# A change to a kernel

A Trainium2 kernel in Tile. Each change is traced through the code before it is run; then its result is given, and at the end why.

## The inputs

The reference program's inputs, by name, type and shape:

~~~text
x: float32 [32, 256, 256]
ctx_1024: float32 [32, 256, 256]
mask_1x1xSxS2_ik0: int32 [1, 1, 256, 256]
L0_attn_Wqa: float32 [256, 64]
L0_attn_Wqb: float32 [64, 256]
L0_attn_Wkva: float32 [256, 32]
L0_attn_Wkvb: float32 [32, 128]
L0_attn_Wout: float32 [256, 256]
L0_attn_bout: float32 [256]
L0_xattn_wq: float32 [256, 256]
L0_xattn_bq: float32 [256]
L0_xattn_wk: float32 [256, 256]
L0_xattn_bk: float32 [256]
L0_xattn_wv: float32 [256, 256]
L0_xattn_bv: float32 [256]
L0_xattn_wo: float32 [256, 256]
L0_xattn_bo: float32 [256]
L0_ffn_w1: float32 [1024, 256]
L0_ffn_b1: float32 [1024]
L0_ffn_w2: float32 [256, 1024]
L0_ffn_b2: float32 [256]
~~~

## The kernel

This version passes the check below.

~~~python
from contextlib import ExitStack
import numpy as np
import concourse.bass as bass
import concourse.tile as tile
from concourse import mybir
from concourse.masks import make_identity
from concourse._compat import with_exitstack
F32 = mybir.dt.float32
F32R = mybir.dt.float32r
BF16 = mybir.dt.bfloat16
F16 = mybir.dt.float16
F8 = mybir.dt.float8e4
I32 = mybir.dt.int32
AF = mybir.ActivationFunctionType
ALU = mybir.AluOpType
AX = mybir.AxisListType
PSUM = bass.MemoryType.PSUM
B, S, E = 32, 256, 256
H, KVH, D = 16, 4, 16
QL, KVL, FF = 64, 32, 1024
P = 128
G = 4
HB = 32
TOK = 2 * S
NI = B * S // TOK
NT = TOK // P
EC = E // P
FC = FF // P
SCALE = D ** -0.5
NEG_CAUSAL = -1.0e30
NEG_MASK = -float(2 ** 32)
HIGHEST = 3.0e38
NO_CAP = float(2 ** 100)
EPS = 1e-5
@with_exitstack
def decoder_layer(
    ctx: ExitStack,
    tc: tile.TileContext,
    x, ctxT, mask,
    w_a, w_q, w_k, w_v, w_out, b_out,
    x_wq, x_bq, x_wk, x_bk, x_wv, x_bv, x_wo, x_bo,
    f_w1, f_b1, f_w2, f_b2,
    cossin, ones2, low, sel,
    out,
):
    nc = tc.nc
    const = ctx.enter_context(tc.tile_pool(name="const", bufs=1))
    act = ctx.enter_context(tc.tile_pool(name="act", bufs=2))
    sm = ctx.enter_context(tc.tile_pool(name="sm", bufs=2))
    p_sc = ctx.enter_context(tc.tile_pool(name="p_sc", bufs=3, space=PSUM))
    p_mm = ctx.enter_context(tc.tile_pool(name="p_mm", bufs=2, space=PSUM))
    def mm_bank(name):
        return p_mm.tile([P, 512], F32, tag="mm", name=name)
    def two_banks(name):
        return p_sc.tile([P, 2, 512], F32, tag="sc", name=name)
    def fetch(t, src):
        nc.sync.dma_start(out=t, in_=src)
        return t
    def load(name, src):
        return fetch(const.tile(list(src.shape), src.dtype, name=name), src)
    def load_x(i):
        xt = act.tile([P, NT, E], F32, tag="x", name=f"x_{i}", bufs=5)
        return fetch(xt, x[i * TOK : (i + 1) * TOK, :].rearrange("(t p) e -> p t e", p=P))
    def load_ctx(i):
        ct = act.tile([P, EC, TOK], F32, tag="ctxT", name=f"ctxT_{i}", bufs=1)
        return fetch(ct, ctxT[:, i * TOK : (i + 1) * TOK].rearrange("(c p) t -> p c t", p=P))
    half = const.tile([P, NT], F32, name="half")
    nc.vector.memset(half, -0.5)
    ident = const.tile([P, P], F32, name="ident")
    make_identity(nc, ident)
    first = load_x(0)
    wa_sb = load("wa_sb", w_a)
    bout_sb = load("bout_sb", b_out)
    wk_f = fetch(sm.tile([P, 2, E], F32, tag="hl", name="wk_f"), w_k)
    wq_f = fetch(sm.tile([P, 2, E], F32, tag="hl", name="wq_f"), w_q)
    cs_sb = load("cs_sb", cossin)
    wv_f = fetch(sm.tile([P, KVH * D], F32, tag="ms", name="wv_f"), w_v)
    low_sb = load("low_sb", low)
    ones2_f = fetch(sm.tile([P, P], F32, tag="ms", name="ones2_f"), ones2)
    sel_f = fetch(act.tile([4 * H, 4, P], F32, tag="oT", name="sel_f"), sel)
    wk_s = const.tile([P, 2, E], F32R, name="wk_s")
    wq_s = [const.tile([P, 2, E], F32R, name=f"wq_{h}") for h in "hl"]
    wv_s = const.tile([P, KVH * D], F32R, name="wv_s")
    ones2_sb = const.tile([P, P], F32R, name="ones2_sb")
    sel_sb = const.tile([4 * H, 4, P], F32R, name="sel_sb")
    causal_qk = const.tile([P, 2, S], BF16, name="causal_qk")
    mb_qk = const.tile([P, 2, S], BF16, name="mb_qk")
    cap_kq = const.tile([P, 2, S], F32, name="cap_kq")
    keep = const.tile([P, S], F32, name="keep")
    w2_q = const.tile([P, FC, E], F8, name="w2_q")
    b2_q = const.tile([P, E], F16, name="b2_q")
    def latent_weights():
        nc.scalar.copy(wq_s[0], wq_f)
        nc.gpsimd.tensor_tensor(wq_s[1], wq_f, wq_s[0].bitcast(F32), ALU.subtract)
        for w, f in ((wk_s, wk_f), (wv_s, wv_f)):
            hi = sm.tile(list(f.shape), F32R, tag="t", name="hi_w")
            nc.scalar.copy(hi, f)
            nc.vector.scalar_tensor_tensor(w, hi.bitcast(F32), low_sb, f, ALU.mult, ALU.add)
    def score_constants():
        nc.vector.tensor_copy(ones2_sb, ones2_f)
        nc.gpsimd.tensor_copy(sel_sb, sel_f)
        tri_f = sm.tile([P, 2, S], F32, tag="t", name="tri_f")
        nc.gpsimd.memset(tri_f, 0.0)
        for c in range(2):
            nc.gpsimd.affine_select(
                out=tri_f[:, c, :], in_=tri_f[:, c, :], compare_op=ALU.is_ge, fill=NEG_CAUSAL,
                base=c * P, pattern=[[-1, S]], channel_multiplier=1,
            )
        nc.vector.tensor_copy(causal_qk, tri_f)
    def striped(name, shape, n, column):
        tiles = []
        for i in range(n):
            t = const.tile(shape, F32, name=f"{name}_{i}")
            nc.gpsimd.memset(t, 0.0)
            if column is not None:
                nc.gpsimd.memset(t[:, :, :, column : column + 1], 1.0)
            tiles.append(t)
        return tiles
    maxima = striped("maxima", [P, 2, 4, HB], 3, None)
    v_self = striped("v_self", [P, NT, KVH, HB], 1, 1)[0]
    v_cross = striped("v_cross", [P, NT, H, HB], 1, 1)[0]
    mask_t = act.tile([P, 2, 2, S], F32, tag="xn", name="mask_t")
    mask_sb = mask_t[:, 0].bitcast(I32)
    w2_f = [
        act.tile([P, FC // 2, E], F32, tag=tag, name=f"w2_f{h}", bufs=1)
        for h, tag in enumerate(("hq", "xnF"))
    ]
    b2_f = sm.tile([P, E], F32, tag="y16", name="b2_f")
    later = {}
    for name, src in (
        ("xwk", x_wk), ("xbk", x_bk), ("xwv", x_wv), ("xbv", x_bv), ("wout", w_out),
        ("xwq", x_wq), ("xbq", x_bq), ("xwo", x_wo), ("xbo", x_bo), ("w1", f_w1), ("b1", f_b1),
    ):
        later[name] = (const.tile(list(src.shape), src.dtype, name=f"{name}_sb"), src)
    xwk_sb, xbk_sb, xwv_sb, xbv_sb, wout_sb, xwq_sb, xbq_sb, xwo_sb, xbo_sb, w1_sb, b1_sb = (
        t for t, _ in later.values()
    )
    def fetch_later(*names):
        for n in names:
            fetch(*later[n])
    def fetch_mask():
        fetch(mask_sb, mask.rearrange("(c p) k -> p c k", p=P))
    def fetch_w2(h):
        fetch(w2_f[h], f_w2[:, h * FC // 2 : (h + 1) * FC // 2, :])
        if h == 1:
            fetch(b2_f, f_b2)
    def cross_mask():
        masked = mask_t[:, 1]
        nc.vector.tensor_scalar(masked, mask_sb, 0.0, None, ALU.is_equal)
        allm = sm.tile([P, 2], F32, tag="ve", name="allm")
        nc.vector.tensor_reduce(allm, masked, AX.X, ALU.min)
        keep_c = sm.tile([P, 2], F32, tag="ve", name="keep_c")
        nc.vector.tensor_scalar(keep_c, allm, -1.0, 1.0, ALU.mult, ALU.add)
        keep_t = act.tile([P, 3, P], F32, tag="oT", name="keep_t")
        nc.vector.memset(keep_t[:, 2], 1.0)
        for c in range(2):
            nc.vector.tensor_scalar(
                masked[:, c, :], masked[:, c, :], keep_c[:, c : c + 1], NEG_MASK,
                ALU.mult, ALU.mult,
            )
            nc.vector.tensor_scalar(
                keep_t[:, c], keep_t[:, 2], keep_c[:, c : c + 1], None, ALU.mult
            )
        nc.vector.tensor_copy(mb_qk, masked)
        return masked, keep_t
    def cross_mask_rows(masked):
        ps = mm_bank("ps_mb")
        for kc in range(2):
            for qc in range(2):
                nc.tensor.transpose(
                    ps[:, kc * S + qc * P : kc * S + (qc + 1) * P],
                    masked[:, qc, kc * P : (kc + 1) * P], ident,
                )
        nc.vector.tensor_scalar(
            cap_kq.rearrange("p c q -> p (c q)"), ps, NO_CAP / -NEG_MASK, NO_CAP, ALU.mult, ALU.add
        )
    def kept_rows(keep_t):
        ps = mm_bank("ps_keep")
        for c in range(2):
            nc.tensor.matmul(
                ps[:, c * P : (c + 1) * P], keep_t[:, c], ident, start=True, stop=True
            )
        nc.vector.tensor_copy(keep, ps[:, :S])
    def values_bias():
        rows = act.tile([P, 3, P], F32, tag="oT", name="bias_rows")
        nc.vector.memset(rows[:, 2], 1.0)
        ps = mm_bank("ps_bias")
        for c in range(EC):
            nc.vector.tensor_scalar(rows[:, c], rows[:, 2], xbv_sb[:, c : c + 1], None, ALU.mult)
            nc.tensor.matmul(
                ps[:, :E], rows[:, c], xwo_sb[:, c, :], start=(c == 0), stop=(c == EC - 1)
            )
        nc.vector.tensor_tensor(xbo_sb, ps[:, :E], xbo_sb, ALU.add)
    def quantized(h):
        nc.vector.tensor_copy(
            w2_q[:, h * FC // 2 : (h + 1) * FC // 2, :], w2_f[h], saturate=False
        )
        if h == 1:
            nc.vector.tensor_copy(b2_q, b2_f)
    class Norm:
        def __init__(self, xin, name):
            self.x, self.name = xin, name
            self.stats = sm.tile([P, NT, 6], F32, tag="stats", name=f"stats_{name}")
            self.mv = sm.tile([P, NT, 2], F32, tag="mv", name=f"mv_{name}")
            self.ve = sm.tile([P, NT], F32, tag="ve", name=f"ve_{name}")
            self.rstd = sm.tile([P, NT], F32, tag="rstd", name=f"rstd_{name}")
            self.shift = sm.tile([P, NT], F32, tag="shift", name=f"shift_{name}")
            self.xn = act.tile([P, NT, E], F32, tag="xn", name=f"xn_{name}")
        def moments(self, t2):
            two = slice(2 * t2, 2 * t2 + 2)
            for t in range(2 * t2, 2 * t2 + 2):
                nc.vector.bn_stats(self.stats[:, t, :], self.x[:, t, :])
                nc.vector.bn_aggr(self.mv[:, t, :], self.stats[:, t, :])
            nc.gpsimd.tensor_scalar(self.ve[:, two], self.mv[:, two, 1], EPS, None, ALU.add)
            nc.gpsimd.tensor_tensor(self.rstd[:, two], self.ve[:, two], half[:, two], ALU.pow)
            nc.gpsimd.tensor_scalar(self.ve[:, two], self.mv[:, two, 0], -1.0, None, ALU.mult)
            nc.gpsimd.tensor_tensor(self.shift[:, two], self.ve[:, two], self.rstd[:, two], ALU.mult)
        def scaled(self, t2, row):
            two = slice(2 * t2, 2 * t2 + 2)
            for t in range(2 * t2, 2 * t2 + 2):
                nc.scalar.activation(
                    self.xn[:, t, :], self.x[:, t, :], AF.Identity,
                    bias=self.shift[:, t : t + 1], scale=self.rstd[:, t : t + 1],
                )
            if row is not None:
                nc.gpsimd.tensor_tensor(
                    self.x[:, two, :], self.x[:, two, :],
                    row.unsqueeze(1).to_broadcast([P, 2, E]), ALU.add,
                )
    def transposed(xn, xnT, c, name):
        ps = mm_bank(f"ps_T_{name}_{c}")
        for t in range(NT):
            nc.tensor.transpose(ps[:, t * P : (t + 1) * P], xn[:, t, c * P : (c + 1) * P], ident)
        nc.scalar.copy(xnT[:, c, :], ps)
    def spread(job, t, part, e):
        queue = nc.scalar if job.first and e == 1 else nc.sync
        queue.dma_start(out=t, in_=part[e * 64 : (e + 1) * 64])
    def queries(job, c, hl):
        for e in range(2):
            g = 2 * c + e
            t = act.tile([P, TOK], F32R, tag=f"q{g}{job.set}", name=f"q{g}_{job.name}", bufs=1)
            rows = t.bitcast(F32).rearrange("(r s) t -> s r t", s=2)
            for s in range(2):
                spread(job, rows[s], hl[:, s, :].bitcast(F32), e)
            job.q[g] = t
    def keys(job, c, hl):
        for e in range(2):
            g = 2 * c + e
            t = act.tile([P, 2, TOK], F32R, tag=f"k{g}{job.set}", name=f"k{g}_{job.name}", bufs=1)
            rows = t.bitcast(F32).rearrange("(r s) h t -> s r h t", s=2)
            for s in range(2):
                spread(job, rows[s], hl.bitcast(F32), e)
            job.k[g] = [t[:, h, :] for h in range(2)]
    def halves(name):
        return sm.tile([P, 2, TOK], F32R, tag="hl", name=f"hl_{name}")
    def split(name, r):
        hl = halves(name)
        nc.scalar.copy(hl[:, 0, :], r)
        nc.gpsimd.tensor_tensor(hl[:, 1, :], r, hl[:, 0, :].bitcast(F32), ALU.subtract)
        return hl
    def rope(name, parts, a, b, r):
        ps = mm_bank(f"ps_r_{name}")
        for m in range(2):
            for n, w in enumerate(parts):
                nc.tensor.matmul(
                    ps[:, m * S : (m + 1) * S], w[:, m, :], a[:, b * S : (b + 1) * S],
                    start=(n == 0), stop=(n == len(parts) - 1),
                )
        t = sm.tile([P, 2, S], F32, tag="t", name=f"t_{name}")
        nc.vector.tensor_tensor(t, ps.rearrange("p (m s) -> p m s", m=2), cs_sb, ALU.mult)
        nc.gpsimd.tensor_tensor(r[:, b * S : (b + 1) * S], t[:, 0, :], t[:, 1, :], ALU.add)
    def dense_pair(ps, t2, lhs, w, chunks):
        for t in range(2):
            for c in range(chunks):
                o = (2 * t2 + t) * P
                nc.tensor.matmul(
                    ps[:, t * E : (t + 1) * E], lhs[:, c, o : o + P], w[:, c, :],
                    start=(c == 0), stop=(c == chunks - 1),
                )
    class Job:
        def __init__(self, name, n, causal):
            self.name, self.set, self.causal, self.first = name, n % 2, causal, n == 0
            self.q, self.k = {}, {}
            self.num = {}
            self.mx, self.nmT, self.wT = {}, {}, {}
    units = [(g, b) for g in range(G) for b in range(2)]
    turn = [0]
    def row_max(job, u):
        g, b = units[u]
        mx = maxima[turn[0] % len(maxima)]
        turn[0] += 1
        pts = [two_banks(f"s1_{job.name}_{u}_{hp}") for hp in range(2)]
        for c in range(2):
            w = (c + 1) * P if job.causal else S
            for n, k_ in enumerate(job.k[g]):
                for j in range(4):
                    r = j * HB
                    nc.tensor.matmul(
                        pts[j // 2][:, j % 2, c * S : c * S + w],
                        job.q[g][r : r + HB, b * S + c * P : b * S + (c + 1) * P],
                        k_[r : r + HB, b * S : b * S + w],
                        start=(c == 0 and n == 0), stop=(c == 1 and n == 1),
                    )
        m = sm.tile([P, 2, 4], F32, tag="m", name=f"m_{job.name}_{u}")
        for j in range(4):
            if j == 2:
                catch_up()
            for c in range(2):
                w = (c + 1) * P if job.causal else S
                ms = sm.tile([P, S], F32, tag="ms", name=f"ms_{job.name}_{u}_{j}_{c}")
                nc.vector.tensor_tensor_reduce(
                    ms[:, :w], pts[j // 2][:, j % 2, c * S : c * S + w],
                    (causal_qk if job.causal else mb_qk)[:, c, :w],
                    -1.0, HIGHEST, ALU.add, ALU.min, m[:, c, j : j + 1],
                )
        nc.gpsimd.tensor_copy(mx.bitcast(F32R)[:, :, :, 0], m)
        nc.gpsimd.tensor_tensor(mx[:, :, :, 1], m, mx[:, :, :, 0], ALU.subtract)
        job.mx[u] = mx
    def max_rows(job, u):
        mx = job.mx.pop(u)
        ps = mm_bank(f"ps_max_{job.name}_{u}")
        for c in range(2):
            nc.tensor.transpose(
                ps[:, c * P : (c + 1) * P], mx[:, c].rearrange("p j r -> p (j r)"), ident
            )
        nmT = sm.tile([P, S], F32R, tag="nmT", name=f"nmT_{job.name}_{u}")
        nc.scalar.copy(nmT, ps[:, :S])
        job.nmT[u] = nmT
    waiting = []
    def capped(wT):
        cap = cap_kq.rearrange("p c q -> p (c q)").unsqueeze(1).to_broadcast([P, 2, 2 * S])
        nc.vector.tensor_tensor(wT, wT, cap, ALU.min)
    def catch_up():
        while waiting:
            capped(waiting.pop(0))
    def weigh(job, u):
        g, b = units[u]
        nmT = job.nmT.pop(u)
        pts = [two_banks(f"s2_{job.name}_{u}_{hp}") for hp in range(2)]
        for c in range(2):
            q0 = c * P if job.causal else 0
            kc = slice(b * S + c * P, b * S + (c + 1) * P)
            for n in range(3):
                for j in range(4):
                    r = j * HB
                    nc.tensor.matmul(
                        pts[j // 2][:, j % 2, c * S : c * S + S - q0],
                        job.k[g][n][r : r + HB, kc] if n < 2 else ones2_sb[r : r + HB, :],
                        job.q[g][r : r + HB, b * S + q0 : (b + 1) * S]
                        if n < 2 else nmT[r : r + HB, q0:S],
                        start=(c == 0 and n == 0), stop=(c == 1 and n == 2),
                    )
        job.wT[u] = pts
    def exponential(job, u, hp):
        n = S + P if job.causal else 2 * S
        for pt in [job.wT[u][hp]]:
            wT = sm.tile([P, 2, 2 * S], F32, tag=f"wT{hp}", name=f"wT_{job.name}_{u}_{hp}")
            nc.scalar.activation(wT[:, :, :n], pt[:, :, :n], AF.Exp, scale=SCALE)
            if job.causal:
                for jj in range(2):
                    o = wT[:, jj, :].rearrange("p (c x) -> p c x", c=4)[:, ::2, :]
                    nc.gpsimd.affine_select(
                        out=o, in_=o, compare_op=ALU.is_ge, fill=0.0, base=0,
                        pattern=[[0, 2], [1, P]], channel_multiplier=-1,
                    )
            elif hp == 0:
                capped(wT)
            else:
                waiting.append(wT)
            job.wT[u][hp] = wT
    def values(job, u):
        g, b = units[u]
        av = mm_bank(f"av_{job.name}_{u}")
        wTs = job.wT.pop(u)
        for c in range(2):
            q0 = c * P if job.causal else 0
            for j in range(4):
                head = g if job.causal else 4 * g + j
                nc.tensor.matmul(
                    av[j * HB : (j + 1) * HB, q0:S],
                    job.v[:, 2 * b + c, head, :],
                    wTs[j // 2][:, j % 2, c * S : c * S + S - q0],
                    start=(c == 0), stop=(c == 1),
                )
        if b == 0:
            job.num[g] = sm.tile([P, TOK], F32, tag="num", name=f"num_{job.name}_{g}", bufs=3)
        nc.scalar.copy(job.num[g][:, b * S : (b + 1) * S], av[:, :S])
        if b == 1:
            gather(job, g, job.num.pop(g))
    def gather(job, g, num):
        if g == 0:
            job.oT = act.tile([P, EC, TOK], F32, tag="oT", name=f"oT_{job.name}")
            job.den = sm.tile([2 * H, S], F32, tag="den", name=f"den_{job.name}")
        for b in range(2):
            nc.sync.dma_start(
                out=job.den[b * H + 4 * g : b * H + 4 * g + 4, :],
                in_=num[1::HB, b * S : (b + 1) * S],
            )
        nc.sync.dma_start(
            out=job.oT[g % 2 * 64 : g % 2 * 64 + 64, g // 2, :],
            in_=num.rearrange("(r s) t -> s r t", s=2)[0],
        )
    def invert(job):
        job.rec_f = sm.tile([2 * H, S], F32, tag="rec", name=f"rec_{job.name}", bufs=1)
        nc.vector.reciprocal(job.rec_f, job.den)
    def rounded(job):
        job.rec = sm.tile([4 * H, S], F32R, tag="rechl", name=f"rechl_{job.name}", bufs=1)
        hi = job.rec[: 2 * H]
        nc.scalar.copy(hi, job.rec_f)
        nc.gpsimd.tensor_tensor(job.rec[2 * H :], job.rec_f, hi.bitcast(F32), ALU.subtract)
    def divide(job, c):
        ps = mm_bank(f"ps_d_{job.name}_{c}")
        for b in range(2):
            nc.tensor.matmul(
                ps[:, b * S : (b + 1) * S], sel_sb[:, 2 * c + b, :], job.rec,
                start=True, stop=True,
            )
        nc.vector.tensor_tensor(job.oT[:, c, :], ps, job.oT[:, c, :], ALU.mult)
    jobs, steps = [], []
    order = [("a", 0), ("a", 1)]
    for i in range(NI - 2):
        order += [("x", i), ("a", i + 2)]
    order += [("x", NI - 2), ("x", NI - 1)]
    where = {}
    for n, (kind, i) in enumerate(order):
        job = Job(f"{kind}{i}", n, kind == "a")
        where[kind, i] = (8 * n, job)
        steps += [(job, u) for u in range(8)]
    places = {}
    def at(pos, fn, rank=0):
        places.setdefault(round(2 * pos), []).append((rank, fn))
    def entries(i):
        s0, ja = where["a", i]
        c0, jx = where["x", i]
        st = {}
        tight = i in (0, NI - 1)
        def load():
            st["x"] = first if i == 0 else load_x(i)
        def ln(name, t2, pos, gap):
            def moments():
                if t2 == 0:
                    st["norm"] = Norm(st["x"], f"{name}{i}")
                st["norm"].moments(t2)
            def scaled():
                st["norm"].scaled(t2, {"a": bout_sb, "x": xbo_sb, "f": None}[name])
            at(pos, moments, 1)
            at(pos + gap, scaled, 1)
        def tr(name):
            def run():
                tag = "xnF" if name == "f" else "xnT"
                st["xnT"] = act.tile([P, EC, TOK], F32, tag=tag, name=f"xnT_{name}{i}", bufs=1)
                for c in range(EC):
                    transposed(st["norm"].xn, st["xnT"], c, f"{name}{i}")
            return run
        def lat():
            ps = mm_bank(f"ps_lat_{i}")
            for c in range(EC):
                nc.tensor.matmul(
                    ps[: QL + KVL, :], wa_sb[:, c, :], st["xnT"][:, c, :],
                    start=(c == 0), stop=(c == EC - 1),
                )
            hl = halves(f"lat_{i}")
            n = QL + KVL
            nc.scalar.copy(hl[:n, 0, :], ps[:n])
            nc.vector.tensor_tensor(hl[:n, 1, :], ps[:n], hl[:n, 0, :].bitcast(F32), ALU.subtract)
            hl = hl.bitcast(F32)
            st["lq"] = sm.tile([P, TOK], F32R, tag="lq", name=f"lq_{i}", bufs=1)
            st["lk"] = sm.tile([P, TOK], F32R, tag="lk", name=f"lk_{i}", bufs=1)
            for s in range(4):
                nc.sync.dma_start(
                    out=st["lk"].bitcast(F32)[s * KVL : (s + 1) * KVL], in_=hl[QL:n, s % 2, :]
                )
            for s in range(2):
                nc.sync.dma_start(
                    out=st["lq"].bitcast(F32)[s * QL : (s + 1) * QL], in_=hl[:QL, s, :]
                )
        def rotated(kind, c, pos):
            def run():
                r = st[kind, c] = sm.tile([P, TOK], F32, tag="r", name=f"r{kind}_{i}_{c}")
                parts = [w[:, :, c * P : (c + 1) * P] for w in (wq_s if kind == "q" else [wk_s])]
                for b in range(2):
                    rope(f"{kind}{i}_{c}_{b}", parts, st["l" + kind], b, r)
            def behind():
                (keys if kind == "k" else queries)(ja, c, split(f"{kind}{i}_{c}", st[kind, c]))
            at(pos, run)
            at(pos + 0.5, behind, 1)
        def value():
            ja.v = v_self
            ps = mm_bank(f"ps_v_{i}")
            for t in range(NT):
                nc.tensor.matmul(
                    ps[:, t * KVH * D : (t + 1) * KVH * D],
                    st["lk"][:, t * P : (t + 1) * P], wv_s, start=True, stop=True,
                )
            nc.scalar.copy(
                ja.v[:, :, :, 0::2],
                ps[:, : NT * KVH * D].rearrange("p (t h d) -> p t h d", t=NT, h=KVH),
            )
        def out_proj(job, w, t2):
            def run():
                ps = mm_bank(f"ps_o_{job.name}_{t2}")
                dense_pair(ps, t2, job.oT, w, EC)
                y = st["x"][:, 2 * t2 : 2 * t2 + 2, :].rearrange("p t e -> p (t e)")
                nc.vector.tensor_tensor(y, ps, y, ALU.add)
            return run
        def ctx_in():
            st["ctx"] = load_ctx(i)
        def xkey(c):
            def run():
                ps = mm_bank(f"ps_xk_{i}_{c}")
                for k in range(EC):
                    nc.tensor.matmul(
                        ps, xwk_sb[:, k, c * P : (c + 1) * P], st["ctx"][:, k, :],
                        start=(k == 0), stop=(k == EC - 1),
                    )
                hl = halves(f"xk{i}_{c}")
                b = xbk_sb[:, c : c + 1]
                nc.scalar.activation(hl[:, 0, :], ps, AF.Identity, bias=b)
                nc.vector.scalar_tensor_tensor(
                    hl[:, 1, :], ps, b, hl[:, 0, :].bitcast(F32), ALU.add, ALU.subtract
                )
                keys(jx, c, hl)
            return run
        def xvalue(t2):
            def run():
                jx.v = v_cross
                ps = mm_bank(f"ps_xv_{i}_{t2}")
                dense_pair(ps, t2, st["ctx"], xwv_sb, EC)
                for t in range(2):
                    nc.scalar.copy(
                        jx.v[:, 2 * t2 + t, :, 0::2],
                        ps[:, t * E : (t + 1) * E].rearrange("p (h d) -> p h d", h=H),
                    )
            return run
        def xquery(c, pos):
            def run():
                ps = mm_bank(f"ps_xq_{i}_{c}")
                for k in range(EC):
                    nc.tensor.matmul(
                        ps, xwq_sb[:, k, c * P : (c + 1) * P], st["xnT"][:, k, :],
                        start=(k == 0), stop=(k == EC - 1),
                    )
                r = sm.tile([P, TOK], F32, tag="r", name=f"rx_{i}_{c}")
                nc.vector.scalar_tensor_tensor(
                    r.rearrange("p (b s) -> p b s", b=2),
                    ps.rearrange("p (b s) -> p b s", b=2), xbq_sb[:, c : c + 1],
                    keep.unsqueeze(1).to_broadcast([P, 2, S]), ALU.add, ALU.mult,
                )
                st["x", c] = r
            at(pos, run)
            at(pos + 0.5, lambda: queries(jx, c, split(f"xq{i}_{c}", st["x", c])), 1)
        def hidden(f):
            def run():
                if f == 0:
                    st["hq"] = act.tile([P, FC, TOK], F8, tag="hq", name=f"hq_{i}", bufs=1)
                ps = mm_bank(f"ps_h_{i}_{f}")
                for c in range(EC):
                    nc.tensor.matmul(
                        ps, w1_sb[:, c, f * P : (f + 1) * P], st["xnT"][:, c, :],
                        start=(c == 0), stop=(c == EC - 1),
                    )
                nc.scalar.activation(
                    st["hq"][:, f, :], ps, AF.Relu, bias=b1_sb[:, f : f + 1], saturate=False
                )
            return run
        def final(t2, pos):
            def run():
                ps = mm_bank(f"ps_y_{i}_{t2}")
                dense_pair(ps, t2, st["hq"], w2_q, FC)
                y16 = sm.tile([P, 2, E], F16, tag="y16", name=f"y16_{i}_{t2}")
                nc.vector.tensor_tensor(
                    y16, ps.rearrange("p (t e) -> p t e", t=2),
                    b2_q.unsqueeze(1).to_broadcast([P, 2, E]), ALU.add,
                )
                y = st["x"][:, 2 * t2 : 2 * t2 + 2, :]
                nc.gpsimd.tensor_tensor(y, y, y16, ALU.add)
            def store():
                o = i * TOK + 2 * t2 * P
                nc.sync.dma_start(
                    out=out[o : o + 2 * P, :].rearrange("(t p) e -> p t e", p=P),
                    in_=st["x"][:, 2 * t2 : 2 * t2 + 2, :],
                )
            at(pos, run)
            at(pos + 0.5, store, 1)
        if i == 0:
            p = dict(load=-16, ln=-14, gap=0.5, tr=-12, lat=-11, k0=-9, q0=-8, k1=0.5, q1=1.5, v=2.5)
        elif i == 1:
            p = dict(load=-12, ln=-0.5, gap=1, tr=2, lat=3, k0=4.5, q0=5.5, k1=6.5, q1=7.5, v=10.5)
            p = {k: v if k == "gap" else v - 8 for k, v in p.items()}
        elif i == 2:
            p = dict(load=-16, ln=-14.5, gap=1, tr=-8, lat=-7, k0=-5.5, q0=-4.5, k1=-3.5, q1=-2.5, v=0.5)
        else:
            p = dict(load=-16, ln=-14.5, gap=1, tr=-11, lat=-10, k0=-7.5, q0=-6.5, k1=-5.5, q1=-4.5, v=0.5)
        at(s0 + p["load"], load)
        for t2 in range(2):
            ln("a", t2, s0 + p["ln"] + t2 * p["gap"], p["gap"])
        at(s0 + p["tr"], tr("a"))
        at(s0 + p["lat"], lat)
        for c in range(EC):
            for kind in "kq":
                rotated(kind, c, s0 + p[f"{kind}{c}"])
        at(s0 + p["v"], value)
        if i in (0, NI - 1):
            p = dict(inv=11.5, div=12.5, o=13, gap=0.5, tr=14.5, q0=15, q1=15.5, k0=10.5, k1=11.5)
        else:
            p = dict(inv=12.5, div=13.5, o=14.5, gap=1, tr=17, q0=17.5, q1=19.5, k0=16, k1=19)
        at(s0 + p["inv"], lambda: invert(ja), 1)
        at(s0 + p["inv"] + 0.5, lambda: rounded(ja), 1)
        p.update(
            {NI - 1: dict(ctx=-8.5, v0=2.5, v1=2.5)}.get(i, dict(ctx=-12, v0=-4, v1=-1))
        )
        p.update({
            NI - 2: dict(inv2=11.5, div2=12.5, o2=13.5, gap2=1, tr2=16, h=[16.5 + f / 2 for f in range(FC)], y0=22.5, y1=23),
            NI - 1: dict(inv2=11.5, div2=13, o2=13.5, gap2=0.5, tr2=15.5, h=[16 + f / 2 for f in range(FC)], y0=20, y1=20.5),
        }.get(i, dict(inv2=11.5, div2=12.5, o2=13.5, gap2=1, tr2=16, h=[17, 18, 19, 20, 21, 22, 23, 26], y0=26.5, y1=31.5)))
        at(c0 + p["ctx"], ctx_in)
        at(c0 + p["inv2"], lambda: invert(jx), 1)
        at(c0 + p["inv2"] + 0.5, lambda: rounded(jx), 1)
        for c in range(EC):
            at(s0 + p["div"], lambda c=c: divide(ja, c))
            at(s0 + p["o"] + c * p["gap"], out_proj(ja, wout_sb, c))
            ln("x", c, s0 + p["o"] + c * p["gap"], p["gap"])
            xquery(c, s0 + p[f"q{c}"])
            at(s0 + p[f"k{c}"], xkey(c))
            at(c0 + p[f"v{c}"], xvalue(c))
            at(c0 + p["div2"], lambda c=c: divide(jx, c))
            at(c0 + p["o2"] + c * p["gap2"], out_proj(jx, xwo_sb, c))
            ln("f", c, c0 + p["o2"] + c * p["gap2"], p["gap2"])
            final(c, c0 + p[f"y{c}"])
        at(s0 + p["tr"], tr("x"))
        at(c0 + p["tr2"], tr("f"))
        for f in range(FC):
            at(c0 + p["h"][f], hidden(f))
    for i in range(NI):
        entries(i)
    at(-11.5, latent_weights)
    at(-9.5, score_constants)
    at(-1, fetch_mask)
    at(0.5, lambda: fetch_later("xwk", "xbk", "xwv", "xbv"))
    at(2.5, lambda: fetch_later("wout", "xwq", "xbq", "xwo", "xbo"))
    for h in range(2):
        at(4 + h, lambda h=h: fetch_w2(h))
    at(6, lambda: fetch_later("w1", "b1"))
    found = []
    at(4, lambda: found.extend(cross_mask()))
    at(5, lambda: cross_mask_rows(found[0]))
    at(5.5, lambda: kept_rows(found[1]))
    at(6.5, values_bias)
    for h in range(2):
        at(7.5 + h, lambda h=h: quantized(h))
    ctx.enter_context(tc.manual_schedule(engines={mybir.EngineType.PE, mybir.EngineType.DVE, mybir.EngineType.Activation, mybir.EngineType.Pool, mybir.EngineType.SP}))
    n = len(steps)
    for p in range(min(places), max(places) + 1):
        s, b = p // 2, p % 2
        got = lambda lag: steps[s - lag] if s >= 0 and 0 <= s - lag < n else None
        if b == 0:
            if got(0):
                row_max(*got(0))
            else:
                catch_up()
            if got(1):
                max_rows(*got(1))
        else:
            if got(2):
                weigh(*got(2))
                exponential(*got(2), 0)
            if got(3):
                values(*got(3))
            if got(2):
                exponential(*got(2), 1)
        for _, fn in sorted(places.get(p, []), key=lambda place: place[0]):
            fn()
def _column(b):
    return np.ascontiguousarray(b.reshape(-1, P).T)
def _chunks(w):
    return np.ascontiguousarray(w.reshape(-1, P, w.shape[1]).transpose(1, 0, 2))
def _swap(w):
    return w.reshape(w.shape[0], -1, 2)[:, :, ::-1].reshape(w.shape)
def _both(w):
    return np.ascontiguousarray(np.stack([w, _swap(w)], axis=1))
def _constants():
    inv = (np.float32(1.0) / np.float32(10000.0) ** (np.arange(0, D, 2, dtype=np.float32) / np.float32(D))).astype(np.float32)
    f = np.outer(np.arange(S, dtype=np.float32), inv).astype(np.float32)
    cs = np.zeros((P // D, D, 2, S), np.float32)
    c, s = np.cos(f).T, np.sin(f).T
    cs[:, 0::2, 0], cs[:, 1::2, 0] = c, c
    cs[:, 0::2, 1], cs[:, 1::2, 1] = -s, s
    sel = np.zeros((2, 2, 2, 8, 2, 2, 8, D), np.float32)
    for b in range(2):
        for c in range(2):
            for h in range(8):
                sel[:, b, c, h, c, b, h] = 1.0
    low = np.zeros((P, 1), np.float32)
    low[2 * KVL :] = -1.0
    ones2 = np.zeros((4, HB, P), np.float32)
    ones2[:, :2] = 1.0
    return {"cossin": cs.reshape(P, 2, S), "ones2": ones2.reshape(P, P), "low": low, "sel": sel.reshape(4 * H, 4, P)}
def _layout(a):
    wkvb = a["L0_attn_Wkvb"].reshape(KVL, KVH, D, 2)
    every = lambda b: np.ascontiguousarray(np.broadcast_to(b, (P, b.shape[0])))
    return {
        "x": a["x"].reshape(B * S, E),
        "ctxT": np.ascontiguousarray(a["ctx_1024"].reshape(B * S, E).T),
        "mask": a["mask_1x1xSxS2_ik0"].reshape(S, S),
        "w_a": _chunks(np.concatenate([a["L0_attn_Wqa"], a["L0_attn_Wkva"]], axis=1)),
        "w_q": np.tile(_both(a["L0_attn_Wqb"]), (2, 1, 1)),
        "w_k": np.tile(_both(np.repeat(wkvb[..., 0], H // KVH, axis=1).reshape(KVL, H * D)), (4, 1, 1)),
        "w_v": np.tile(wkvb[..., 1].reshape(KVL, KVH * D), (4, 1)),
        "w_out": _chunks(a["L0_attn_Wout"]),
        "b_out": every(a["L0_attn_bout"]),
        "x_wq": _chunks(a["L0_xattn_wq"].T),
        "x_bq": _column(a["L0_xattn_bq"]),
        "x_wk": _chunks(a["L0_xattn_wk"].T),
        "x_bk": _column(a["L0_xattn_bk"]),
        "x_wv": _chunks(a["L0_xattn_wv"].T),
        "x_bv": _column(a["L0_xattn_bv"]),
        "x_wo": _chunks(a["L0_xattn_wo"].T),
        "x_bo": every(a["L0_xattn_bo"]),
        "f_w1": _chunks(a["L0_ffn_w1"].T),
        "f_b1": np.ascontiguousarray(a["L0_ffn_b1"].reshape(FC, P).T),
        "f_w2": _chunks(a["L0_ffn_w2"].T),
        "f_b2": every(a["L0_ffn_b2"]),
        **_constants(),
    }
def kernel(**inputs):
    import concourse.bacc as _bacc
    from concourse.bass_utils import run_bass_kernel_spmd as _run
    arrays = _layout({k: np.asarray(v) for k, v in inputs.items()})
    nc = _bacc.Bacc("TRN2", target_bir_lowering=False, num_devices=1)
    feeds, args = {}, []
    for name, v in arrays.items():
        v = np.ascontiguousarray(v)
        feeds[f"in_{name}"] = v
        args.append(
            nc.dram_tensor(f"in_{name}", v.shape, mybir.dt.from_np(v.dtype), kind="ExternalInput").ap()
        )
    args.append(nc.dram_tensor("out_y", (B * S, E), F32, kind="ExternalOutput").ap())
    with tile.TileContext(nc) as tc:
        decoder_layer(tc, *args)
    r = _run(nc, [feeds], core_ids=[0])
    return r.results[0]["out_y"].reshape(B, S, E)
~~~

## The check

Each version is built for the chip and then run in the instruction-level simulator with its race detector on. The run must end, and the outputs must be finite and agree with the reference within bounds. A version can fail by a data race, a semaphore race, a deadlock, NaN or inf, wrong values, a read of memory that it has not written, or a refusal by the build. The simulator fills memory that was never written with NaN and refuses most reads of bytes that still belong to an earlier tile. Tile gives a tile its slot at its first write; tiles of one tag take their slots in the order in which the code first writes them, while other ready work may be reordered; a deadlock over slots is found when the kernel is built. The race detector takes semaphore waits and drains, with what follows from them, as order. Queue order serves between TensorE's matmuls and transposes, except in the row-tile case below; on another engine it does not order a compute instruction's write after an earlier compute instruction's read, whatever the distance. It also counts as data races, when nothing orders them, two engines on one PSUM bank and 32-partition quadrant, reads included; two matmuls from different row tiles of one tiling mode into one bank and quadrant; and two Pool instructions in which different Q7 cores both read or both write the same 16 partitions, the cores being counted from each operand's start partition. A wait on an engine's compute instruction covers its earlier compute instructions. Most reads of SBUF or PSUM bytes last written under another tensor's name are refused, padding included.

## Change 1, to the kernel above

~~~diff
--- before.py
+++ after.py
@@ -71,12 +71,12 @@
     first = load_x(0)
     wa_sb = load("wa_sb", w_a)
     bout_sb = load("bout_sb", b_out)
-    wk_f = fetch(sm.tile([P, 2, E], F32, tag="hl", name="wk_f"), w_k)
-    wq_f = fetch(sm.tile([P, 2, E], F32, tag="hl", name="wq_f"), w_q)
+    wk_f = fetch(sm.tile([P, 2, E], F32, tag="hl", name="wk_f", bufs=3), w_k)
+    wq_f = fetch(sm.tile([P, 2, E], F32, tag="hl", name="wq_f", bufs=3), w_q)
     cs_sb = load("cs_sb", cossin)
-    wv_f = fetch(sm.tile([P, KVH * D], F32, tag="ms", name="wv_f"), w_v)
+    wv_f = fetch(sm.tile([P, KVH * D], F32, tag="ms", name="wv_f", bufs=1), w_v)
     low_sb = load("low_sb", low)
-    ones2_f = fetch(sm.tile([P, P], F32, tag="ms", name="ones2_f"), ones2)
+    ones2_f = fetch(sm.tile([P, P], F32, tag="nmT", name="ones2_f"), ones2)
     sel_f = fetch(act.tile([4 * H, 4, P], F32, tag="oT", name="sel_f"), sel)
     wk_s = const.tile([P, 2, E], F32R, name="wk_s")
     wq_s = [const.tile([P, 2, E], F32R, name=f"wq_{h}") for h in "hl"]
@@ -85,7 +85,7 @@
     sel_sb = const.tile([4 * H, 4, P], F32R, name="sel_sb")
     causal_qk = const.tile([P, 2, S], BF16, name="causal_qk")
     mb_qk = const.tile([P, 2, S], BF16, name="mb_qk")
-    cap_kq = const.tile([P, 2, S], F32, name="cap_kq")
+    cap_kq = const.tile([P, 2, S], BF16, name="cap_kq")
     keep = const.tile([P, S], F32, name="keep")
     w2_q = const.tile([P, FC, E], F8, name="w2_q")
     b2_q = const.tile([P, E], F16, name="b2_q")
@@ -116,16 +116,16 @@
                 nc.gpsimd.memset(t[:, :, :, column : column + 1], 1.0)
             tiles.append(t)
         return tiles
-    maxima = striped("maxima", [P, 2, 4, HB], 3, None)
+    maxima = striped("maxima", [P, 2, 4, HB], 2, None)
     v_self = striped("v_self", [P, NT, KVH, HB], 1, 1)[0]
     v_cross = striped("v_cross", [P, NT, H, HB], 1, 1)[0]
-    mask_t = act.tile([P, 2, 2, S], F32, tag="xn", name="mask_t")
+    mask_t = act.tile([P, 2, 2, S], F32, tag="xn", name="mask_t", bufs=1)
     mask_sb = mask_t[:, 0].bitcast(I32)
     w2_f = [
         act.tile([P, FC // 2, E], F32, tag=tag, name=f"w2_f{h}", bufs=1)
         for h, tag in enumerate(("hq", "xnF"))
     ]
-    b2_f = sm.tile([P, E], F32, tag="y16", name="b2_f")
+    b2_f = sm.tile([P, E], F32, tag="y16", name="b2_f", bufs=1)
     later = {}
     for name, src in (
         ("xwk", x_wk), ("xbk", x_bk), ("xwv", x_wv), ("xbv", x_bv), ("wout", w_out),
@@ -205,7 +205,7 @@
             self.ve = sm.tile([P, NT], F32, tag="ve", name=f"ve_{name}")
             self.rstd = sm.tile([P, NT], F32, tag="rstd", name=f"rstd_{name}")
             self.shift = sm.tile([P, NT], F32, tag="shift", name=f"shift_{name}")
-            self.xn = act.tile([P, NT, E], F32, tag="xn", name=f"xn_{name}")
+            self.xn = act.tile([P, NT, E], F32, tag="xn", name=f"xn_{name}", bufs=1)
         def moments(self, t2):
             two = slice(2 * t2, 2 * t2 + 2)
             for t in range(2 * t2, 2 * t2 + 2):
@@ -252,7 +252,7 @@
                 spread(job, rows[s], hl.bitcast(F32), e)
             job.k[g] = [t[:, h, :] for h in range(2)]
     def halves(name):
-        return sm.tile([P, 2, TOK], F32R, tag="hl", name=f"hl_{name}")
+        return sm.tile([P, 2, TOK], F32R, tag="hl", name=f"hl_{name}", bufs=3)
     def split(name, r):
         hl = halves(name)
         nc.scalar.copy(hl[:, 0, :], r)
@@ -303,11 +303,9 @@
                     )
         m = sm.tile([P, 2, 4], F32, tag="m", name=f"m_{job.name}_{u}")
         for j in range(4):
-            if j == 2:
-                catch_up()
             for c in range(2):
                 w = (c + 1) * P if job.causal else S
-                ms = sm.tile([P, S], F32, tag="ms", name=f"ms_{job.name}_{u}_{j}_{c}")
+                ms = sm.tile([P, S], F32, tag="ms", name=f"ms_{job.name}_{u}_{j}_{c}", bufs=1)
                 nc.vector.tensor_tensor_reduce(
                     ms[:, :w], pts[j // 2][:, j % 2, c * S : c * S + w],
                     (causal_qk if job.causal else mb_qk)[:, c, :w],
@@ -327,12 +325,11 @@
         nc.scalar.copy(nmT, ps[:, :S])
         job.nmT[u] = nmT
     waiting = []
-    def capped(wT):
+    def catch_up():
         cap = cap_kq.rearrange("p c q -> p (c q)").unsqueeze(1).to_broadcast([P, 2, 2 * S])
-        nc.vector.tensor_tensor(wT, wT, cap, ALU.min)
-    def catch_up():
         while waiting:
-            capped(waiting.pop(0))
+            wT = waiting.pop(0)
+            nc.vector.tensor_tensor(wT, wT, cap, ALU.min)
     def weigh(job, u):
         g, b = units[u]
         nmT = job.nmT.pop(u)
@@ -354,7 +351,7 @@
     def exponential(job, u, hp):
         n = S + P if job.causal else 2 * S
         for pt in [job.wT[u][hp]]:
-            wT = sm.tile([P, 2, 2 * S], F32, tag=f"wT{hp}", name=f"wT_{job.name}_{u}_{hp}")
+            wT = sm.tile([P, 2, 2 * S], F32, tag=f"wT{hp}", name=f"wT_{job.name}_{u}_{hp}", bufs=3)
             nc.scalar.activation(wT[:, :, :n], pt[:, :, :n], AF.Exp, scale=SCALE)
             if job.causal:
                 for jj in range(2):
@@ -363,8 +360,6 @@
                         out=o, in_=o, compare_op=ALU.is_ge, fill=0.0, base=0,
                         pattern=[[0, 2], [1, P]], channel_multiplier=-1,
                     )
-            elif hp == 0:
-                capped(wT)
             else:
                 waiting.append(wT)
             job.wT[u][hp] = wT
@@ -383,14 +378,14 @@
                     start=(c == 0), stop=(c == 1),
                 )
         if b == 0:
-            job.num[g] = sm.tile([P, TOK], F32, tag="num", name=f"num_{job.name}_{g}", bufs=3)
+            job.num[g] = sm.tile([P, TOK], F32, tag="num", name=f"num_{job.name}_{g}")
         nc.scalar.copy(job.num[g][:, b * S : (b + 1) * S], av[:, :S])
         if b == 1:
             gather(job, g, job.num.pop(g))
     def gather(job, g, num):
         if g == 0:
             job.oT = act.tile([P, EC, TOK], F32, tag="oT", name=f"oT_{job.name}")
-            job.den = sm.tile([2 * H, S], F32, tag="den", name=f"den_{job.name}")
+            job.den = sm.tile([2 * H, S], F32, tag="den", name=f"den_{job.name}", bufs=1)
         for b in range(2):
             nc.sync.dma_start(
                 out=job.den[b * H + 4 * g : b * H + 4 * g + 4, :],
@@ -436,7 +431,7 @@
         tight = i in (0, NI - 1)
         def load():
             st["x"] = first if i == 0 else load_x(i)
-        def ln(name, t2, pos, gap):
+        def ln(name, t2, pos, pos2):
             def moments():
                 if t2 == 0:
                     st["norm"] = Norm(st["x"], f"{name}{i}")
@@ -444,7 +439,7 @@
             def scaled():
                 st["norm"].scaled(t2, {"a": bout_sb, "x": xbo_sb, "f": None}[name])
             at(pos, moments, 1)
-            at(pos + gap, scaled, 1)
+            at(pos2, scaled, 1)
         def tr(name):
             def run():
                 tag = "xnF" if name == "f" else "xnT"
@@ -567,7 +562,7 @@
             def run():
                 ps = mm_bank(f"ps_y_{i}_{t2}")
                 dense_pair(ps, t2, st["hq"], w2_q, FC)
-                y16 = sm.tile([P, 2, E], F16, tag="y16", name=f"y16_{i}_{t2}")
+                y16 = sm.tile([P, 2, E], F16, tag="y16", name=f"y16_{i}_{t2}", bufs=1)
                 nc.vector.tensor_tensor(
                     y16, ps.rearrange("p (t e) -> p t e", t=2),
                     b2_q.unsqueeze(1).to_broadcast([P, 2, E]), ALU.add,
@@ -583,50 +578,48 @@
             at(pos, run)
             at(pos + 0.5, store, 1)
         if i == 0:
-            p = dict(load=-16, ln=-14, gap=0.5, tr=-12, lat=-11, k0=-9, q0=-8, k1=0.5, q1=1.5, v=2.5)
+            p = dict(load=-16, m=(-14, -13.5), n=(-13, -12.5), tr=-12, lat=-11, k=(-9, 0.5), q=(-8, 1.5), v=2.5)
         elif i == 1:
-            p = dict(load=-12, ln=-0.5, gap=1, tr=2, lat=3, k0=4.5, q0=5.5, k1=6.5, q1=7.5, v=10.5)
-            p = {k: v if k == "gap" else v - 8 for k, v in p.items()}
-        elif i == 2:
-            p = dict(load=-16, ln=-14.5, gap=1, tr=-8, lat=-7, k0=-5.5, q0=-4.5, k1=-3.5, q1=-2.5, v=0.5)
+            p = dict(load=-20, m=(-8.5, -7.5), n=(-7.5, -6.5), tr=-6, lat=-5, k=(-3.5, -1.5), q=(-2.5, -0.5), v=2.5)
         else:
-            p = dict(load=-16, ln=-14.5, gap=1, tr=-11, lat=-10, k0=-7.5, q0=-6.5, k1=-5.5, q1=-4.5, v=0.5)
+            p = dict(load=-27, m=(-20.5, -18.5), n=(-16.5, -15.5), tr=-14, lat=-13, k=(-11.5, -6.5), q=(-10.5, -5.5), v=1)
         at(s0 + p["load"], load)
-        for t2 in range(2):
-            ln("a", t2, s0 + p["ln"] + t2 * p["gap"], p["gap"])
+        for c in range(2):
+            ln("a", c, s0 + p["m"][c], s0 + p["n"][c])
         at(s0 + p["tr"], tr("a"))
         at(s0 + p["lat"], lat)
         for c in range(EC):
             for kind in "kq":
-                rotated(kind, c, s0 + p[f"{kind}{c}"])
+                rotated(kind, c, s0 + p[kind][c])
         at(s0 + p["v"], value)
         if i in (0, NI - 1):
-            p = dict(inv=11.5, div=12.5, o=13, gap=0.5, tr=14.5, q0=15, q1=15.5, k0=10.5, k1=11.5)
+            p = dict(inv=11.5, div=12.5, o=(13, 13.5), n=(13.5, 14), tr=14.5, q=(-1, -0.5), k=(-5, -4), ctx=-8, v=(3.5, 4))
+            if i == 0:
+                p.update(ctx=-13, v=(-2, 0))
         else:
-            p = dict(inv=12.5, div=13.5, o=14.5, gap=1, tr=17, q0=17.5, q1=19.5, k0=16, k1=19)
+            p = dict(inv=12, div=14.5, o=(15.5, 16.5), n=(18.5, 18.5), tr=20, q=(-3, -1), k=(-8, 1), ctx=-13, v=(-2, 0))
+            if i == NI - 2:
+                p.update(k=(-8, -1.5), v=(-2, -0.5))
+        p.update({
+            NI - 2: dict(inv2=13, div2=14.5, o2=(15.5, 16.5), n2=(16.5, 17.5), tr2=18, h=[18.5 + f / 2 for f in range(FC)], y=(23.5, 24)),
+            NI - 1: dict(inv2=12.5, div2=14, o2=(14.5, 15), n2=(15, 15.5), tr2=16.5, h=[17 + f / 2 for f in range(FC)], y=(21, 21.5)),
+        }.get(i, dict(inv2=13, div2=14.5, o2=(15.5, 16.5), n2=(16.5, 17.5), tr2=18, h=(19, 19.5, 20, 20.5, 21, 21.5, 22, 23), y=(25.5, 26.5))))
         at(s0 + p["inv"], lambda: invert(ja), 1)
         at(s0 + p["inv"] + 0.5, lambda: rounded(ja), 1)
-        p.update(
-            {NI - 1: dict(ctx=-8.5, v0=2.5, v1=2.5)}.get(i, dict(ctx=-12, v0=-4, v1=-1))
-        )
-        p.update({
-            NI - 2: dict(inv2=11.5, div2=12.5, o2=13.5, gap2=1, tr2=16, h=[16.5 + f / 2 for f in range(FC)], y0=22.5, y1=23),
-            NI - 1: dict(inv2=11.5, div2=13, o2=13.5, gap2=0.5, tr2=15.5, h=[16 + f / 2 for f in range(FC)], y0=20, y1=20.5),
-        }.get(i, dict(inv2=11.5, div2=12.5, o2=13.5, gap2=1, tr2=16, h=[17, 18, 19, 20, 21, 22, 23, 26], y0=26.5, y1=31.5)))
         at(c0 + p["ctx"], ctx_in)
         at(c0 + p["inv2"], lambda: invert(jx), 1)
         at(c0 + p["inv2"] + 0.5, lambda: rounded(jx), 1)
         for c in range(EC):
             at(s0 + p["div"], lambda c=c: divide(ja, c))
-            at(s0 + p["o"] + c * p["gap"], out_proj(ja, wout_sb, c))
-            ln("x", c, s0 + p["o"] + c * p["gap"], p["gap"])
-            xquery(c, s0 + p[f"q{c}"])
-            at(s0 + p[f"k{c}"], xkey(c))
-            at(c0 + p[f"v{c}"], xvalue(c))
+            at(s0 + p["o"][c], out_proj(ja, wout_sb, c))
+            ln("x", c, s0 + p["o"][c], s0 + p["n"][c])
+            xquery(c, c0 + p["q"][c])
+            at(c0 + p["k"][c], xkey(c))
+            at(c0 + p["v"][c], xvalue(c))
             at(c0 + p["div2"], lambda c=c: divide(jx, c))
-            at(c0 + p["o2"] + c * p["gap2"], out_proj(jx, xwo_sb, c))
-            ln("f", c, c0 + p["o2"] + c * p["gap2"], p["gap2"])
-            final(c, c0 + p[f"y{c}"])
+            at(c0 + p["o2"][c], out_proj(jx, xwo_sb, c))
+            ln("f", c, c0 + p["o2"][c], c0 + p["n2"][c])
+            final(c, c0 + p["y"][c])
         at(s0 + p["tr"], tr("x"))
         at(c0 + p["tr2"], tr("f"))
         for f in range(FC):
@@ -650,26 +643,31 @@
         at(7.5 + h, lambda h=h: quantized(h))
     ctx.enter_context(tc.manual_schedule(engines={mybir.EngineType.PE, mybir.EngineType.DVE, mybir.EngineType.Activation, mybir.EngineType.Pool, mybir.EngineType.SP}))
     n = len(steps)
+    sums = {}
+    for k, (job, u) in enumerate(steps):
+        sums.setdefault(k + (3 if job.causal else 4), []).append((job, u))
     for p in range(min(places), max(places) + 1):
         s, b = p // 2, p % 2
         got = lambda lag: steps[s - lag] if s >= 0 and 0 <= s - lag < n else None
         if b == 0:
             if got(0):
                 row_max(*got(0))
-            else:
-                catch_up()
             if got(1):
                 max_rows(*got(1))
         else:
             if got(2):
                 weigh(*got(2))
                 exponential(*got(2), 0)
-            if got(3):
-                values(*got(3))
+            for unit in sums.get(s, []):
+                values(*unit)
             if got(2):
                 exponential(*got(2), 1)
-        for _, fn in sorted(places.get(p, []), key=lambda place: place[0]):
-            fn()
+        for rank in range(2):
+            for r, fn in places.get(p, []):
+                if r == rank:
+                    fn()
+            if b == 0 and rank == 0:
+                catch_up()
 def _column(b):
     return np.ascontiguousarray(b.reshape(-1, P).T)
 def _chunks(w):
~~~

### Trace

1. The diff, in order.
 - Tag `hl` goes to 3 slots, tag `ms` to 1, and `ones2_f` moves from `ms` to `nmT`.
 - `cap_kq` becomes BF16.
 - `maxima` goes from 3 tiles to 2.
 - `mask_t` and `self.xn`, both tag `xn`, go to `bufs=1`.
 - `b2_f` and `y16` go to 1 slot.
 - `row_max` loses its mid-loop `catch_up()`; `capped` is folded into `catch_up`, and both `wT` halves are queued.
 - `wT0` and `wT1` go to 3 slots, `num` to 2, `den` to 1.
 - `ln` takes an explicit second position, and most position tables change.
 - `values` for cross jobs runs at lag 4 rather than 3.
 - `catch_up()` runs between rank 0 and rank 1 of each even half-step.

2. Space, in bytes per partition after the change.
 - Const: the matrices, striped tiles and weights come to 51,712, and six small tiles at 32 bytes bring it to 51,904.
 - Act: `x` 20,480, `ctxT` 4,096, `oT` 8,192, `xn` 4,096, `hq`, `xnF` and `xnT` 12,288, q tiles 16,384, k tiles 32,768, in all 98,304.
 - Sm: `hl` 12,288, `ms` 1,024, `t` 4,096, `y16` 1,024, `nmT` 2,048, `r` 4,096, `lq` and `lk` 4,096, `num` 4,096, `den`, `rec` and `rechl` 3,072, `wT` 24,576, small tags about 512, in all 60,928.
 - The sum is 211,136. The Trainium skill's SBUF page gives about 208 KiB usable, 212,992. It fits by about 1.8 KiB.

3. Preload tags. `ones2_f` is [128,128] F32, 512 bytes, in a 1,024-byte `nmT` slot. It is read by `tensor_copy(ones2_sb, ones2_f)` at -9.5, long before the first `nmT` at step 1. `wv_f` in the single `ms` slot is read at -11.5, before `row_max` at 0. `wk_f` and `wq_f` are also read at -11.5. These close.

4. `cap_kq` as BF16. The write is a VectorE `tensor_scalar` from PSUM into SBUF, and the read is the second SBUF input of a `min` against F32 `wT`. The narrow-write rule concerns PSUM outputs, so it does not apply. The values are 2^100 for an unmasked pair and `NO_CAP + NEG_MASK * NO_CAP / -NEG_MASK` = 0 for a masked one; both are exact in BF16. It closes.

5. `maxima` with two tiles. Unit u writes buffer u%2 at step u; `max_rows` reads it at step u+1 after `row_max` of u+1 has written the other; unit u+2 writes it again at step u+2. Tile tracks that write-after-read, and no read comes later in the code than the reuse. It closes.

6. Cross values at lag 4. Unit k gets `wT` at k+2. `hp=0` and `hp=1` are queued in `waiting` there, capped by `catch_up()` at even half-step k+3, and read by `values` at k+4. Three slots: at k+4, `exponential(..., 0)` of unit k+2 comes first and takes the third slot while k and k+1 are held, and `values` of k follows. Unit k+3 takes the slot that k freed. At a change from cross to causal jobs, step s may hold both a lag-4 and a lag-3 unit, and the `for unit in sums.get(s, [])` loop runs both in order. No cycle arises here.

7. Tag `xn` with one slot. Who holds it, and until when? The first tile is `xn_a0`: `n=(-13, -12.5)` with s0 = 0, and `tr=-12` reads it last. The second first-written tile is `mask_t`, through `at(-1, fetch_mask)`, whose DMA writes `mask_sb`, a view of `mask_t`. It waits for the `tr` transposes of -12 and can then run.

8. When is `mask_t` finished? `at(4, lambda: found.extend(cross_mask()))` reads `mask_sb` and rewrites `masked = mask_t[:, 1]`. `at(5, lambda: cross_mask_rows(found[0]))` then transposes `masked[:, qc, kc * P : (kc + 1) * P]` on TensorE. Those four transposes are the last access, at half-step 10. Neither position is touched by the diff.

9. Who next needs the slot? Job a1 has `order` index 1, so s0 = 8. The new table for `i == 1` gives `n=(-7.5, -6.5)` and `tr=-6`: `scaled` at 0.5 and 1.5, `tr("a")` at 2. So `xn_a1` is first written by the ScalarE activation at half-step 1, between the mask's first write at -2 and its last read at 10. The old table also put `ln` at 8-8.5 = -0.5, with `scaled` at 0.5, but with two slots: `xn_a0` and `mask_t` took one each, and `xn_a1` took the one that `xn_a0` had left at -12. The second slot is what let the two lifetimes overlap.

10. Can the mask's transposes run first? `manual_schedule` names PE, DVE, Activation, Pool and SP, so each engine keeps the written order. On TensorE, `tr("a")` of a1 at half-step 4 reads `xn_a1` and stands ahead of `cross_mask_rows` at half-step 10. So ScalarE's write of `xn_a1` waits for the slot, the slot waits for TensorE's transposes of `masked`, and those sit behind TensorE's transposes of `xn_a1`, which wait for ScalarE's write. That is a cycle.

11. Would it break if the mask tile came after `xn_a1` in the tag? The first writes are at half-steps -2 and 1, so the mask is first. A second cycle lies on VectorE: `cross_mask` at half-step 8 stands behind `lat` of a1 at 8-5 = 3, half-step 6, whose `tensor_tensor` needs PSUM results computed from `xnT` of a1. The hold does not depend on timing.

12. Other one-slot tags, briefly. `b2_f` in `y16` is written at 5 and read at 8.5 by `quantized(1)`; the first `y16` is at c0 + 25.5 = 41.5. `den` of a job is first written by `gather` of g = 0, after its unit 1, and read by `invert` some nine steps later, ahead of the next job's `gather`. `ms` is a VectorE scratch output that nothing reads. None of these is met before half-step 1.

13. Weighing. Steps 7 to 11 show a slot wait that no order of completion can satisfy, met near the start of the steps and found as the builder allots slots. Space fits, and the riskier-looking lag-4 change closes. The forecast is a deadlock over the single `xn` slot, between `mask_t` and `xn_a1`.

Verdict before the run: it deadlocks (chance of passing: 4 in 100).

### Result

The version deadlocked.

~~~text
DeadlockException: Deadlock detected!
Tile xn_a1_268 (needed by I-331, InstActivation from kernel.py::221) is waiting for a slot of tag 'xn' of pool 'act' (bufs=1); all of that tag's slots are held by mask_t_119.
If the tiles on a line above must be live at the same time, raise bufs= for their tag or give some of them another tag.
  line 736, in kernel: with tile.TileContext(nc) as tc:
~~~

## Trying a fix

Step 10's cycle: xn_a1_268 (I-331) waits for the one xn slot, held by mask_t_119. The mask needs another 4,096-byte slot, free until step 5: xnF, if w2_f1 follows. Likewise ve_a2 spans 3.5 to 5.5, so allm and keep_c would need a third ve slot.

~~~diff
--- before.py
+++ after.py
@@ -120,5 +120,5 @@
     v_self = striped("v_self", [P, NT, KVH, HB], 1, 1)[0]
     v_cross = striped("v_cross", [P, NT, H, HB], 1, 1)[0]
-    mask_t = act.tile([P, 2, 2, S], F32, tag="xn", name="mask_t", bufs=1)
+    mask_t = act.tile([P, 2, 2, S], F32, tag="xnF", name="mask_t", bufs=1)
     mask_sb = mask_t[:, 0].bitcast(I32)
     w2_f = [
@@ -148,5 +148,5 @@
         masked = mask_t[:, 1]
         nc.vector.tensor_scalar(masked, mask_sb, 0.0, None, ALU.is_equal)
-        allm = sm.tile([P, 2], F32, tag="ve", name="allm")
+        allm = sm.tile([P, 2], F32, tag="m", name="allm")
         nc.vector.tensor_reduce(allm, masked, AX.X, ALU.min)
         keep_c = sm.tile([P, 2], F32, tag="ve", name="keep_c")
@@ -633,5 +633,5 @@
     at(2.5, lambda: fetch_later("wout", "xwq", "xbq", "xwo", "xbo"))
     for h in range(2):
-        at(4 + h, lambda h=h: fetch_w2(h))
+        at(4 + 2 * h, lambda h=h: fetch_w2(h))
     at(6, lambda: fetch_later("w1", "b1"))
     found = []
~~~

The mask holds xnF from -1 to 5, w2_f1 from 6 to 8.5, and xnT_f0 starts at 34. The xn tiles then never overlap. With allm in tag m, keep_c takes the ve slot beside ve_a2. Space stays 211,136 bytes. The remaining risk is den and the k1 keys, whose next DMA stands just ahead of the old tile's last read; no cycle shows there, so passing is likelier than not. Chance of passing: 77 in 100.

The patched version passed the check.

The run confirms that the three hunks together pass; it was not on a chip, and neither the `ve` cycle nor the `allm` hunk was tested alone. The patch cures the `xn` cycle for the check and keeps the single slot. It gives up an earlier fetch: `w2_f1` is fetched at 6 rather than 5. By the code, tag `hq` could serve likewise, with `w2_f0` fetched after 5 and before 7.5; that was not run.

## Why change 1 failed

A tile's first write waits until its slot's holder has had its last use, and under `manual_schedule` each engine keeps the written order. A last use that stands behind a reader of the waiting tile can therefore never come. The rule comes from the code and the message. Before the change, the pool's default of two slots let a1's normalised tile take the slot that a0's had left.

On a chip. The build stops while the instructions are being ordered, so no program exists and nothing reaches a chip.

The trace in hindsight. Steps 9 and 10 decided it. Step 11's VectorE cycle is a sound second path, and step 2's total of 211,136 bytes recounts.

Step 12 is false twice on `den`. "some nine steps later": the first `gather` stands 7 or 7.5 steps before `invert`. "ahead of the next job's `gather`": for a cross job followed by a causal one, `gather` of the next job falls at half-step 2(c0 + 12) + 1, and `inv2=13` at 2(c0 + 13), one half-step later. The one-slot `den` then makes SP wait for the reciprocal. The patched version keeps these lines and passes, so that wait is no deadlock there.

The closing "None of these is met before half-step 1" is also false for `ms`, which `row_max` of unit 0 writes at half-step 0; that reuse is harmless, since `wv_f` was read at position -11.5. Step 4's value of 0 for a masked pair does not hold in a row that is masked throughout: `keep_c` is 0 there, so the cap is 2^100, which BF16 also holds exactly. The trace also passes over tag `ve`, whose two slots the moved positions of a2 lead, by the code, into a cycle of their own; no run showed it alone.

To carry over. When a tag drops to one slot, list its tiles by first write and check that each one's last use comes before the next one's first write in the order in which the code writes them, setup tiles that borrow the tag included. Where the order is reversed, look for a cycle through the queues. Repeat the count, with the tag's own number of slots, for any tag whose tiles move in the schedule.
